# A change to a kernel

A Trainium2 kernel in raw Bass. Each change is traced through the code before it is run; then its result is given, and at the end why.

## The inputs

From the reference program:

~~~python
kernel_name = 'mk_flamingo_gated_d1_seqx_r8_c08aa6'
~~~

The reference program's inputs, by name, type and shape:

~~~text
x: float32 [128, 64, 128]
ctx_1024: float32 [128, 64, 128]
g_xattn: float32 [1]
g_ffn: float32 [1]
L0_ffn_router_w: float32 [8, 128]
L0_ffn_experts_bias: float32 [8]
L0_ffn_w1: float32 [8, 128, 256]
L0_ffn_w3: float32 [8, 128, 256]
L0_ffn_w2: float32 [8, 256, 128]
L0_ffn_sw1: float32 [1, 128, 256]
L0_ffn_sw3: float32 [1, 128, 256]
L0_ffn_sw2: float32 [1, 256, 128]
~~~

## The kernel

This version passes the check below. Parts that the changes do not touch are left out, as marked.

~~~python
import concourse.bass as bass
from concourse import mybir
from contextlib import ExitStack
def gated_attention_moe(nc, x, ctx_in, g_xattn, g_ffn, router_w, experts_bias, w1, w3, w2, sw1, sw3, sw2, out):
    fp32 = mybir.dt.float32
    bf16 = mybir.dt.bfloat16
    i32 = mybir.dt.int32
    ALU = mybir.AluOpType
    ACT = mybir.ActivationFunctionType
    X = mybir.AxisListType.X
    P = 128
    B, S, D = x.shape
    NH = 16
    HD = D // NH
    E, _, H = w1.shape
    HC = H // P
    K = 2
    T = 8
    TILE = [4, 8, 8, 8, 8, 8, 8, 8, 4]
    CHUNKS = len(TILE)
    OFF = [sum(TILE[:c]) for c in range(CHUNKS + 1)]
# ... lines 22 to 24 left out
    NEG = -1e30
    DW = D + 2
    SETS = [[0, 1, 2, 3], [4, 5, 6, 7], [8]]
    SET = {c: u for u, cs in enumerate(SETS) for c in cs}
    LAST = [cs[-1] for cs in SETS]
    SPAN = 128
    IDLE = (E - 1) * SPAN + 96
    ROUND = 12582912.0
# ... lines 33 to 35 left out
    DONE = [sure(c) - (sure(c - 1) if c and SET[c - 1] == SET[c] else 0) for c in range(CHUNKS)]
    MOST = max(DONE)
    assert MOST <= P
    QUAD = 2
    PLAIN = range(CHUNKS - 3, CHUNKS)
    SCALED = OFF[PLAIN[0]] // 2
    LATE = {c: 2 * sum(TILE[a] for a in PLAIN if a < c) for c in PLAIN}
    BY_ACT = [range(1, 9), range(7)]
    def tiles_of(w, c, act):
        return sum(TILE[a] for a in range(c) if (a in BY_ACT[w]) == act)
    def chunks_of(w, c, act):
        return sum((a in BY_ACT[w]) == act for a in range(c))
    YR, WR, XG, XN, XT, PR, PV = 6, 8, 16, 3, 1, 3, 6
    WIDTH = [(NH - g) * HD for g in range(NH)]
    ADDED = [[g for g in range(1, 8, 2)] for c in range(CHUNKS)]
    SUMMED = [[g for g in range(NH) if g not in some] for some in ADDED]
    SUMMED_LOW = [max(g for g in some if g < NH // 2) for some in SUMMED]
    def sums_to(c, g):
        return sum(map(len, SUMMED[:c])) + sum(a <= g for a in SUMMED[c])
    def adds_to(c, g):
        return sum(map(len, ADDED[:c])) + sum(a <= g for a in ADDED[c])
    HALF_D = D // 2
    HEADS = [(0, NH // 2, NH // 2), (NH // 2, NH, NH)]
    RPAIRS = [(c, r, min(2, n - r)) for c, n in enumerate(DONE) for r in range(0, n, 2)]
    RPAIR = {(c, r + a): i for i, (c, r, w) in enumerate(RPAIRS) for a in range(w)}
    BLOCK = {(c, r): b for b, (c, r) in enumerate((c, r) for c, n in enumerate(DONE) for r in range(n))}
    BLOCKS = list(BLOCK)
    SPAIRS = [(c, t) for c in range(CHUNKS) for t in range(0, TILE[c], 2)]
    HALF = T // 2
    HALVES = [TILE[c] // HALF for c in range(CHUNKS)]
    HALVED = [OFF[c] // HALF for c in range(CHUNKS + 1)]
# ... lines 67 to 76 stand in the diff
              ('act', 'chain'): 0.2, ('act', 'again'): 6.3, ('act', 'sil'): -1.4, ('act', 'xrT'): 4.1,
              ('act', 'yr'): -1.8, ('pe', 'sums'): 1.3, ('pe', 'chain'): 2.6, ('pe', 'turn'): 2.0,
              ('pe', 'upR'): 4.5, ('pe', 'upS'): 5.2, ('pe', 'down'): 2.9}
# ... lines 80 to 91 stand in the diff
        free["sp"] = 12.
        streams = {}
        def put(engine, name, key, dur, deps):
            streams.setdefault((engine, name), []).append((key, dur, deps))
        def waits(*keys):
            return [(k, HOP) for k in keys if k is not None]
        for c in range(CHUNKS):
            u, last, n = SET[c], c in LAST, TILE[c]
            halves = range(HALVES[c])
# ... lines 101 to 107 left out
            else:
                put("dve", "ln1a", ("ln1a", c), share_of(c, .05, 2.2), landed)
                put("dve", "ln1a", ("mom1", c), share_of(c, .4, 1.2), waits(("inv1", c - 1) if c else None))
# ... lines 111 to 117 left out
            for h in range(2):
                put("dve", "scores", ("max", c, h), share_of(c, .07, .55 + .55 * h), [])
            for h in range(2):
                put("dve", "scores", ("sub", c, h), share_of(c, .07, .58 + .55 * h),
                    waits(("pv", c - 1, NH - 1) if c else None, ("sum", c - 1, 1) if c else None))
            put("act", "exp", ("exp", c), share_of(c, 2.7, 1.6), waits(("sub", c, 1)))
            def after(c, g):
                return ("add", c, g) if g in ADDED[c] else ("SUM", c, g)
            for g in range(NH):
                past = (c, g - PV) if g >= PV else (c - 1, g - PV + NH)
                put("dve", "values", ("pv", c, g), diagonal(c, g),
                    waits(("exp", c), after(*past) if past[0] >= 0 else None))
                for a in (g - 1, g) if g == NH - 1 else (g - 1,):
                    if a in ADDED[c]:
                        put("dve", "values", ("add", c, a), diagonal(c, a), waits(("pv", c, a)))
# ... lines 133 to 139 stand in the diff
            put("dve", "chain", ("att", c), share_of(c, .25, 1.1),
                waits(("SUM", c, SUMMED[c][-1]), ("sum", c, 1)) +
                ([] if c < 2 else waits(("xo", OFF[c - 1] // 2 - 1)) if c - 2 in PLAIN else [(("res", c - 2), 6.)]))
            put("dve", "chain", ("x1", c), share_of(c, .12, 1.17), waits(("load", c)))
            if c in BY_ACT[1]:
                for q in range(n // 2):
                    put("act", "chain", ("nsum2", c, q), 1.0, waits(("x1", c)))
                for q in range(n // 2):
                    put("act", "chain", ("nsq2", c, q), 1.0 + .25 * (q == 0) + .25 * (2 * q + 2 == n), waits(("inv2", c - 1) if c else None))
            else:
                put("dve", "chain", ("ln2a", c), share_of(c, .05, 2.2), [])
                put("dve", "chain", ("mom2", c), share_of(c, .4, 1.2), waits(("inv2", c - 1) if c else None))
            summed = ("nsq2", c, n // 2 - 1) if c in BY_ACT[1] else ("mom2", c)
            put("pool", "inv2", ("inv2", c), 2.4, waits(summed, ("ln2c", c - 2, TILE[c - 2] // 2 - 1) if c > 1 else None))
            free_xn = []
            if c >= XN:
                free_xn = [(("scatter", c - XN, K * TILE[c - XN] // QUAD - 1), 3.)]
            for h in halves:
                put("act", "chain", ("ln2b", c, h), 1.6, waits(("inv2", c)) + free_xn)
            for h in halves:
                put("pe", "chain", ("turn", c, h), .6, waits(("ln2b", c, h), ("att", c)))
                put("act", "chain", ("turned", c, h), .6,
                    waits(("turn", c, h), ("upS", OFF[c - XT + 1] // 2 - 1) if c >= XT else None))
# ... lines 163 to 180 stand in the diff
                    put("dve", "mix", ("mix", c, h), share_of(c, .2, 1.28), [(("back", c), 5.), (("xo", OFF[c + 1] // 2 - 1), HOP)])
            else:
                put("pool", "residual", ("res", c), 1.3, waits(("xo", OFF[c + 1] // 2 - 1), ("ln2c", c, n // 2 - 1)))
                for k in range(K):
                    put("pool", "gather", ("acc", c, k), 1.6, [(("acc", c, 0), 5.)] if k else [(("res", c), 6.)] + [(("post", FINAL[u]), 3.)] + ([(("acc", c - 2, 1), 5.)] if c > 1 else []))
            put("sp", "result", ("result", c), .5,
# ... lines 187 to 193 stand in the diff
            put("pe", "turn", ("tr", i), .2 * w, [(("block", BLOCK[c, r + w - 1]), 3.2)] + waits(("xrT", i - 1) if i else None))
            put("act", "xrT", ("xrT", i), .19 + .08 * w, waits(("tr", i), ("upR", i - 3) if i >= 3 else None))
            put("pe", "upR", ("upR", i), 1.0 * w, [(("block", BLOCK[c, r + w - 1]), 3.8)] + waits(("xrT", i)))
            put("pool", "post", ("post", i), 1.35 * w, waits(("yr", i)))
        for j, (c, t) in enumerate(SPAIRS):
            put("pe", "upS", ("upS", j), 2.0, waits(("turned", c, HALVES[c] - 1)))
        def begin(engine, key, deps):
            if key[0] in ("upR", "upS") and len(seq) >= 2:
                deps = deps + waits(("eo", len(seq) - 2))
# ... lines 203 to 208 left out
        while any(streams.values()):
            best, heads = None, {}
            for (engine, name), tasks in streams.items():
                if tasks:
                    key, dur, deps = tasks[0]
                    at = begin(engine, key, deps)
                    if at is not None:
                        heads.setdefault(engine, []).append((at, name, key, dur))
            for engine, some in heads.items():
                soonest = min(h[0] for h in some)
                pick = min((h for h in some if h[0] <= soonest + AHEAD.get(h[1], .01)),
                           key=lambda h: (URG[engine, h[1]], h[0]))
                if best is None or pick[0] < best[1][0]:
                    best = engine, pick
            engine, (at, name, key, dur) = best
            streams[engine, name].pop(0)
            ends[key] = free[engine] = at + dur
            if key[0] in ("upR", "upS"):
# ... lines 227 to 230 left out
                put("act", "sil", ("sil", n), .06 + .25 * w, waits(key, ("eo", n - 2) if n >= 2 else None))
                put("dve", "eo", ("eo", n), .08 + .29 * w, waits(("sil", n), ("down", n - 2) if n >= 2 else None))
                put("pe", "down", ("down", n), .52 * w, waits(("eo", n), ("evac", n - 1) if n else None))
                if kind == "R":
                    put("act", "yr", ("yr", i), .33 * w, waits(("down", n)) + ([(("post", i - YR), 3.)] if i >= YR else []))
                elif i < SCALED:
                    put("act", "scaled", ("xo", i), .45, waits(("down", n)))
                else:
                    put("dve", "xo", ("xo", i), .48, waits(("down", n)))
# ... lines 240 to 257 left out
    def need(eng, sem, count):
        if count > 0:
            eng.wait_ge(sem, count)
# ... lines 261 to 264 left out
    rows_in = nc.dram_tensor("rows_in", [E * SPAN * P, DW], fp32, kind="Internal").ap()
# ... lines 266 to 274 left out
    with stack:
# ... lines 276 to 285 left out
        bias = sb("bias", [P, E])
        rev = sb("rev", [P, E])
        slot = sb("slot", [P, 1])
# ... lines 289 to 291 left out
        zero = sb("zero", [P, 2])
# ... lines 293 to 297 left out
        xt = sb("xt", [P, 2, T, D])
# ... lines 299 to 320 left out
        lg = sb("lg", [P, T, E])
        lg2 = sb("lg2", [P, T, E])
        eq = sb("eq", [P, T, E])
        key = sb("key", [P, T, E])
        oh = sb("oh", [P, K, T, E])
        mask = sb("mask", [P, T, E], bf16)
        m12 = sb("m12", [P, K, T])
        kk = sb("kk", [P, K, T])
        dd = sb("dd", [P, 2, T])
        posf = sb("posf", [P, T, E])
        posm = sb("posm", [P, K, T, E])
        posr = sb("posr", [P, K, T])
        idx = sb("idx", [P, 2, K, T], i32)
        cur = sb("cur", [P, E])
        front = sb("front", [P, E + 1])
        ahead = sb("ahead", [P, E])
        avail = sb("avail", [P, E])
        prefix = sb("prefix", [P, E + 1])
        origin = sb("origin", [P, E + 1])
        step = sb("step", [P, E])
        passed = sb("passed", [P, E])
        gone = sb("gone", [P, 1])
        upto = sb("upto", [P, E + 1])
        taken = sb("taken", [P, E])
        ones8 = sb("ones8", [P, E])
        table = sb("table", [P, CHUNKS], i32)
        rest = sb("rest", [P, len(SETS), E], i32)
        xr = sb("xr", [P, XG, DW])
        wq = sb("wq", [P, WR, 2 * H])
        xrT = sb("xrT", [P, 3, 2 * P])
        sil = sb("sil", [P, 2, HC, 2 * P])
        eo = sb("eo", [P, 2, HC, 2 * P])
        yr = sb("yr", [P, YR, 2, D])
        xo = sb("xo", [P, OFF[CHUNKS], D])
        ps_o = pb("ps_o", [P, T * D])
        ps_g = [pb(f"ps_g{n}", [P, 2, HC, 2 * P]) for n in range(2)]
        ps_r = pb("ps_r", [P, 512])
        ps_y = pb("ps_y", [P, 512])
        OUT = ps_o[:, :].rearrange("p (h t d) -> p h t d", h=2, t=T)
        TURN = ps_o[:, :].rearrange("p (t d) -> p t d", t=T)
        LOGIT = ps_o[:, 0:T * E].rearrange("p (t e) -> p t e", t=T)
        RANK = ps_o[:, T * E:2 * T * E].rearrange("p (t e) -> p t e", t=T)
# ... lines 363 to 369 stand in the diff
        s_sc = [s["sc0"], s["sc1"]]
        s_xl = [sem(f"s_xl{j}") for j in range(XG)]
        s_wq = [sem(f"s_wq{j}") for j in range(WR)]
        s_ys = [sem(f"s_ys{j}") for j in range(YR)]
        s_acc = [sem(f"s_acc{h}") for h in range(2)]
        s_back = {c: sem(f"s_back{c}") for c in PLAIN}
# ... lines 376 to 386 left out
        def final_posts(c):
            return [(j, max(i for i in range(FINAL[SET[c]] + 1) if i % YR == j)) for j in range(YR)]
# ... lines 389 to 393 left out
        def _(sp):
            def load(c):
# ... lines 396 to 399 left out
                sp.dma_start(xt[:, h, 0:TILE[c]], tokens(x_f, c)).then_inc(s_in[h], 16)
                sp.dma_start(ct[:, h, 0:TILE[c]], tokens(c_f, c)).then_inc(s_ct[h], 16)
            def block_in(b):
# ... lines 403 to 405 left out
                if r == 0:
                    sp.wait_ge(s["tab"], c + 1)
                at = sp.value_load(table[r:r + 1, c:c + 1], min_val=0, max_val=E * SPAN - 1)
                if b >= WR and (b == WR or RPAIR[BLOCKS[b - WR]] > RPAIR[BLOCKS[b - WR - 1]]):
                    sp.wait_ge(s["gu"], PLACE["R", RPAIR[BLOCKS[b - WR]]] + 1)
                sp.dma_start(wq[:, b % WR], wall[bass.ds(at >> 7, 1)].rearrange("e p h -> p (e h)")).then_inc(s_wq[b % WR], 16)
                if r == 0:
                    sp.wait_ge(s_sc[c % 2], SCATTERED[c])
                    if c in LAST:
                        sp.wait_ge(s["zeroed"], 16 * (1 + E * (SET[c] + 1)))
                if b >= XG and (b == XG or RPAIR[BLOCKS[b - XG]] > RPAIR[BLOCKS[b - XG - 1]]):
                    before = RPAIR[BLOCKS[b - XG]]
# ... lines 418 to 424 stand in the diff
            def back(c):
                sp.wait_ge(s["o"], sums_to(CHUNKS - 1, NH))
                for j, last in final_posts(c):
                    sp.wait_ge(s_ys[j], 16 * posted(last))
                for k in range(K):
                    sp.dma_start(late(c, k).rearrange("p t d -> p (t d)"), results_of(c, k)).then_inc(s_back[c], 16)
            def result(c):
                if c in PLAIN:
                    sp.wait_ge(s["mix"], 4 * (c - PLAIN[0] + 1))
                else:
                    sp.wait_ge(s_acc[c % 2], 16 * K * (c // 2 + 1))
                sp.dma_start(tokens(o_f, c), xo[:, OFF[c]:OFF[c + 1]]).then_inc(s["out"], 16)
            load(0)
            sp.dma_start(rw[:], router_w).then_inc(s["small"], 16)
            sp.dma_start(bias[:], experts_bias.partition_broadcast(P)).then_inc(s["small"], 16)
# ... lines 440 to 451 left out
            sp.dma_start(rows_in[IDLE * P:(IDLE + E) * P].rearrange("(n p) d -> p n d", p=P),
                         empty[:].unsqueeze(1).broadcast_to([P, E, DW])).then_inc(s["zeroed"], 16)
# ... lines 454 to 464 left out
            sp.wait_ge(s["out"], 16 * (CHUNKS + 1))
        @block.gpsimd
        def _(pool):
# ... lines 468 to 471 left out
            nc.gpsimd.memset(ones8[:], 1.0).then_inc(s["cst"], 1)
            nc.gpsimd.memset(prefix[:], 0.0).then_inc(s["cst"], 1)
            nc.gpsimd.memset(mhalf[:], -0.5).then_inc(s["cst"], 1)
            nc.gpsimd.memset(zero[:], 0.0).then_inc(s["cst"], 1)
# ... lines 476 to 484 left out
            nc.gpsimd.memset(front[:, E:E + 1], float(IDLE)).then_inc(s["cst"], 1)
            pool.wait_ge(s["ident0"], 3)
            nc.gpsimd.iota(empty_i[:, D + 1:DW], pattern=[[1, 1]], base=TRASH, channel_multiplier=1).then_inc(s["ident"], 1)
# ... lines 488 to 507 left out
            def scatter(c, q):
                n = TILE[c]
                if q == 0:
                    if c >= XN:
                        pool.wait_ge(s_sc[(c - XN) % 2], SCATTERED[c - XN])
                    nc.gpsimd.iota(xn2_i[:, c % XN, :, 0:n, D + 1], pattern=[[n * P, K], [1, n]], base=K * OFF[c] * P,
                                   channel_multiplier=n).then_inc(s["dest"], 1)
                    if c > 1:
                        pool.wait_ge(s_sc[c % 2], SCATTERED[c - 2])
                    pool.wait_ge(s["pos"], c + 1)
                    pool.wait_ge(s["share"], K * (c + 1))
                    pool.wait_ge(s["xnc"], OFF[c + 1])
                    pool.wait_ge(s["dest"], c + 1)
                    if SET[c] and c == SETS[SET[c]][0]:
                        pool.wait_ge(s["zeroed"], 16 * (1 + E * SET[c]))
# ... lines 523 to 529 left out
            def post(i):
                c, r, w = RPAIRS[i]
                pool.wait_ge(s["yev"], i + 1)
# ... lines 533 to 536 left out
            def residual(c):
                pool.wait_ge(s["scaled"], OFF[c + 1] // 2)
                pool.wait_ge(s["x1"], c + 1)
                need(pool, s["res"], 16 * c)
                pool.dma_start(xo[:, OFF[c]:OFF[c + 1]].rearrange("p t d -> p (t d)"),
                               x1[:, c % 2, 0:TILE[c]].rearrange("p t d -> p (t d)"), accum_op=ALU.add).then_inc(s["res"], 16)
            def accumulate(c, k):
                if k == 0:
                    pool.wait_ge(s["res"], 16 * (c + 1))
# ... lines 546 to 562 left out
        def _(dve):
            nc.vector.memset(sc[:], NEG).then_inc(s["route"], 1)
            dve.wait_ge(s["cst"], 11)
            dve.wait_ge(s["ident"], 3)
            dve.wait_ge(s["route"], 1)
            R0 = 1
            def norm_stats(w, c):
                src = xt if w == 0 else x1
# ... lines 571 to 576 left out
                for t in range(TILE[c]):
                    nc.vector.bn_stats(stats[w][:, t, :], src[:, c % 2, t, :]).then_inc(s[f"stats{w}"], 1)
            def moment(w, c):
# ... lines 580 to 585 left out
                nc.vector.tensor_scalar(ve[w][:, 0:n], moments[w][:, 0:n, 1], EPS, None, ALU.add).then_inc(s[f"nmean{w}"], 1)
                nc.vector.tensor_scalar(nmean[w][:, 0:n], moments[w][:, 0:n, 0], -1.0, None, ALU.mult)\
                    .then_inc(s[f"nmean{w}"], 1)
            def over_e(ap):
                return ap.unsqueeze(2).broadcast_to([P, ap.shape[1], E])
            def attend(name, m, g):
                n = TILE[m]
                ch = ct[:, m % 2, 0:n]
                if name in ("max", "sub", "sum"):
                    lo, hi, wide = HEADS[g]
                    part = (slice(None), slice(0, n), slice(lo, hi), slice(0, wide))
                    some = (slice(None), slice(0, n), slice(lo, hi))
                if name == "qk":
                    if g < NH:
# ... lines 600 to 603 left out
                        nc.vector.tensor_tensor(tiled(diag(prod, PR, m, g), n), xn1[:, 0:n, g * HD:], ch[:, :, 0:WIDTH[g]],
                                                ALU.mult).then_inc(s["qk"], 1)
                    if g > 0:
                        dve.wait_ge(s["qk"], NH * m + g)
                        nc.vector.tensor_reduce(sc[:, 0:n, g - 1:NH, g - 1], paired(diag(prod, PR, m, g - 1), n), X,
                                                ALU.add).then_inc(s["score"], 1)
                elif name == "max":
                    dve.wait_ge(s["score"], NH * (m + 1))
                    nc.vector.reduce_max(mx[some], sc[part], X).then_inc(s["mx"], 1)
                elif name == "sub":
                    dve.wait_ge(s["mx"], 2 * m + g + 1)
                    need(dve, s["pv"], NH * m)
                    nc.vector.tensor_tensor(ex[part], sc[part],
                                            mx[some].unsqueeze(3).broadcast_to([P, n, hi - lo, wide]),
                                            ALU.subtract).then_inc(s["sub"], 1)
                elif name == "sum":
                    dve.wait_ge(s["exp"], 2 * m + g + 1)
                    nc.vector.reduce_sum(sm[some], ex[part], X).then_inc(s["sum"], 1)
                    if g == 1:
                        dve.wait_ge(s["sum"], 2 * m + 2)
                        nc.vector.reciprocal(rs[:, 0:n], sm[:, 0:n]).then_inc(s["rs"], 1)
                elif name == "pv":
                    if g == 0:
                        dve.wait_ge(s["exp"], 2 * m + 2)
                    if NH * m + g >= PV:
                        c0, g0 = divmod(NH * m + g - PV, NH)
                        if g0 in ADDED[c0]:
                            dve.wait_ge(s["add"], adds_to(c0, g0))
                        else:
                            dve.wait_ge(s["o"], sums_to(c0, g0))
                    nc.vector.tensor_tensor(paired(diag(pv, PV, m, g), n),
                                            ex[:, 0:n, g:NH, g].unsqueeze(3).broadcast_to([P, n, NH - g, HD]),
                                            by_head(ch)[:, :, 0:NH - g, :], ALU.mult).then_inc(s["pv"], 1)
            def add(m, g):
                n = TILE[m]
# ... lines 639 to 660 stand in the diff
                        nc.vector.tensor_scalar(half_tg[:, 0:1], tg[:, 1:2], -0.5, None, ALU.mult).then_inc(s["halves"], 1)
                        nc.vector.tensor_scalar(half_tg[:, 1:2], tg[:, 1:2], 0.5, None, ALU.mult).then_inc(s["halves"], 1)
                    dve.wait_ge(s["rs"], c + 1)
                    if c > 1 and c - 2 in PLAIN:
                        dve.wait_ge(s["sh"], OFF[c - 1] // 2 - SCALED)
                    elif c > 1:
                        dve.wait_ge(s["res"], 16 * (c - 1))
                    for half in range(2):
                        some = slice(half * NH // 2, (half + 1) * NH // 2)
                        dve.wait_ge(s["o"], sums_to(c, (NH // 2 - 1, NH)[half]))
                        nc.vector.tensor_tensor(by_head(x1[:, h, 0:n])[:, :, some], by_head(OUT[:, half, 0:n]),
                                                rs[:, 0:n, some].unsqueeze(3).broadcast_to([P, n, NH // 2, HD]), ALU.mult)\
                            .then_inc(s["att"], 1)
                elif unit == "x1":
                    dve.wait_ge(s["att"], 2 * (c + 1))
                    nc.vector.scalar_tensor_tensor(x1[:, h, 0:n], x1[:, h, 0:n], tg[:, 0:1], xt[:, h, 0:n], ALU.mult,
# ... lines 677 to 732 stand in the diff
                if n >= 2 and not on_pe(("down", n - 2), up_unit(n)):
                    dve.wait_ge(s["y"], n - 1)
                nc.vector.tensor_tensor(eo[:, n % 2, :, 0:w], sil[:, n % 2, :, 0:w], ps_g[n % 2][:, 1, :, 0:w],
                                        ALU.mult).then_inc(s["eo"], 1)
            def shared(j):
                c, t = SPAIRS[j]
                dve.wait_ge(s["y"], PLACE["S", j] + 1)
                nc.vector.scalar_tensor_tensor(xo[:, OFF[c] + t:OFF[c] + t + 2], tiled(ps_y[:, 0:2 * D], 2), tg[:, 1:2],
                                               x1[:, c % 2, t:t + 2], ALU.mult, ALU.add).then_inc(s["sh"], 1)
            def mix(c, h):
                m, n = 4 * (c - PLAIN[0]) + 2 * h, TILE[c]
                part = slice(h * n // 2, (h + 1) * n // 2)
                dve.wait_ge(s_back[c], 16 * K)
                nc.vector.tensor_tensor(late(c, 0)[:, part], late(c, 0)[:, part], late(c, 1)[:, part], ALU.add)\
                    .then_inc(s["mix"], 1)
                dve.wait_ge(s["sh"], OFF[c + 1] // 2 - SCALED)
                dve.wait_ge(s["mix"], m + 1)
                whole = xo[:, OFF[c] + part.start:OFF[c] + part.stop]
                nc.vector.tensor_tensor(whole, whole, late(c, 0)[:, part], ALU.add)\
                    .then_inc(s["mix"], 1)
            for unit in ORDER["dve"]:
                if unit[0] == "ln1a":
                    norm_stats(0, unit[1])
                elif unit[0] in ("mom1", "mom2"):
                    moment(int(unit[0] == "mom2"), unit[1])
                elif unit[0] in ("qk", "max", "sub", "sum", "pv"):
                    attend(*unit)
                elif unit[0] == "add":
                    add(*unit[1:])
                elif unit[0] == "eo":
# ... lines 763 to 770 stand in the diff
                    finish(*unit)
        @block.scalar
        def _(act):
            act.dma_start(gate[:, 0:1], g_xattn.partition_broadcast(P)).then_inc(s["gates"], 16)
            act.dma_start(gate[:, 1:2], g_ffn.partition_broadcast(P)).then_inc(s["out"], 16)
            act.wait_ge(s["gates"], 16)
            act.wait_ge(s["out"], 16)
            nc.scalar.activation(tg[:], gate[:], ACT.Tanh).then_inc(s["tanh"], 1)
            act.wait_ge(s["rwt"], 1)
            nc.scalar.copy(rwT[:], ps_r[:, 0:E]).then_inc(s["rwtc"], 1)
            def normalise(w, c, ts, copy=0):
                dst = xn1[:] if w == 0 else xn2[:, c % XN, copy, :, 0:D]
                src = xt if w == 0 else x1
                act.wait_ge(s[f"shift{w}"], c + 1)
                for t in ts:
                    nc.scalar.activation(dst[:, t], src[:, c % 2, t], ACT.Identity, bias=shift[w][:, c % 2, t:t + 1],
                                         scale=rstd[w][:, c % 2, t:t + 1]).then_inc(s["xnc" if copy else f"xn{w}"], 1)
            def summed(w, c, q):
                src = xt if w == 0 else x1
# ... lines 790 to 794 left out
                for t in range(2 * q, 2 * q + 2):
                    nc.scalar.activation(junk[w][:, t], src[:, c % 2, t], ACT.Copy, accum_out=sums[w][:, t:t + 1]).then_inc(s[f"sum{w}"], 1)
            def squared(w, c, q):
                src, n = xt if w == 0 else x1, TILE[c]
                if q == 0:
                    act.wait_ge(s[f"sum{w}"], tiles_of(w, c + 1, True))
                    need(act, s[f"shift{w}"], c)
# ... lines 802 to 810 left out
            def finish(unit, c, q=0):
# ... lines 812 to 814 left out
                elif unit == "exp":
                    for g, (lo, hi, wide) in enumerate(HEADS):
                        act.wait_ge(s["sub"], 2 * c + g + 1)
                        part = (slice(None), slice(0, TILE[c]), slice(lo, hi), slice(0, wide))
                        nc.scalar.activation(ex[part], ex[part], ACT.Exp, scale=SCALE).then_inc(s["exp"], 1)
# ... lines 820 to 827 left out
                elif unit == "turned":
                    if c >= XT:
                        act.wait_ge(s["gu"], PLACE["S", OFF[c - XT + 1] // 2 - 1] + 1)
                    act.wait_ge(s["xnt"], OFF[c] + HALF * (q + 1))
                    part = slice(q * HALF, (q + 1) * HALF)
                    nc.scalar.copy(xnT[:, c % XT, part], TURN[:, part]).then_inc(s["xntc"], 1)
                elif unit == "tanh":
                    act.wait_ge(s["d"], c + 1)
                    need(act, s["share"], K * c)
                    nc.scalar.activation(dd[:, 1, 0:TILE[c]], dd[:, 0, 0:TILE[c]], ACT.Tanh, scale=0.5).then_inc(s["th"], 1)
                elif unit == "share":
                    if c == 0:
                        act.wait_ge(s["halves"], 2)
                    act.wait_ge(s["th"], c + 1)
                    for k in range(K):
                        nc.scalar.activation(xn2[:, c % XN, k, 0:TILE[c], D], dd[:, 1, 0:TILE[c]], ACT.Identity,
                                             bias=half_tg[:, 1:2], scale=half_tg[:, k:k + 1]).then_inc(s["share"], 1)
            def gated(n):
                w = P * rows_of(n)
                act.wait_ge(s["gu"], n + 1)
                nc.scalar.activation(sil[:, n % 2, :, 0:w], ps_g[n % 2][:, 0, :, 0:w], ACT.Silu).then_inc(s["sil"], 1)
            def turned(i):
                c, r, w = RPAIRS[i]
                act.wait_ge(s["xt"], i + 1)
                if i >= 3 and not on_pe(("upR", i - 3), ("tr", i)):
                    act.wait_ge(s["gu"], PLACE["R", i - 3] + 1)
                nc.scalar.copy(xrT[:, i % 3, 0:w * P], ps_r[:, 0:w * P]).then_inc(s["turned"], 1)
            def scaled(j):
                c, t = SPAIRS[j]
                act.wait_ge(s["y"], PLACE["S", j] + 1)
                nc.scalar.activation(xo[:, OFF[c] + t:OFF[c] + t + 2], tiled(ps_y[:, 0:2 * D], 2), ACT.Copy, scale=tg[:, 1:2])\
                    .then_inc(s["scaled"], 1)
            def results(i):
                c, r, w = RPAIRS[i]
                act.wait_ge(s["y"], PLACE["R", i] + 1)
                need(act, s_ys[i % YR], 16 * posted(i - YR) if i >= YR else 0)
# ... lines 864 to 866 left out
                last.then_inc(s["yev"], 1)
            for unit in ORDER["act"]:
                if unit[0] == "sil":
                    gated(unit[1])
                elif unit[0] == "xrT":
                    turned(unit[1])
                elif unit[0] == "yr":
                    results(unit[1])
                elif unit[0] == "xo":
                    scaled(unit[1])
# ... lines 877 to 883 left out
        def _(pe):
            pe.wait_ge(s["ident"], 3)
            pe.wait_ge(s["cst"], 11)
            pe.wait_ge(s["small"], 32)
            nc.tensor.transpose(ps_r[:, 0:E], rw[:], ident[0:E, 0:E]).then_inc(s["rwt"], 1)
            pe.wait_ge(s["rwtc"], 1)
# ... lines 890 to 896 stand in the diff
                    pe.wait_ge(s["pv"], NH * m + g + 1)
                products = tiled(diag(pv, PV, m, g), TILE[m])
                split = max(HALF_D - g * HD, 0)
                if split:
                    last = nc.tensor.matmul(OUT[:, 0, 0:TILE[m], g * HD:], ident[:], products[:, :, 0:split],
                                            start=(g == 0), stop=(g == SUMMED_LOW[m]))
                last = nc.tensor.matmul(OUT[:, 1, 0:TILE[m], max(g * HD - HALF_D, 0):], ident[:], products[:, :, split:],
# ... lines 904 to 910 left out
            def logit(c):
                pe.wait_ge(s["xntc"], HALVED[c + 1])
                for t in range(TILE[c]):
                    last = nc.tensor.matmul(LOGIT[:, t], xnT[:, c % XT, t], rwT[:], start=True, stop=True)
                last.then_inc(s["logit"], 1)
            def rank(c):
                n = TILE[c]
                pe.wait_ge(s["mask"], c + 1)
                nc.tensor.matmul(RANK[:, 0:n], below[:], mask[:, 0:n], start=True, stop=False)
                for d in range(1, n):
                    nc.tensor.matmul(RANK[:, d:n], ones[:], mask[:, 0:n - d], start=False, stop=(d == n - 1))
                for t in range(n):
                    last = nc.tensor.matmul(COUNT, ones[:], mask[:, t], start=(t == 0), stop=(t == n - 1))
                last.then_inc(s["rank"], 1)
            def turn_rows(i):
# ... lines 926 to 931 left out
                last.then_inc(s["xt"], 1)
            def up_shared(j):
# ... lines 934 to 939 left out
                if n >= 2 and not on_pe(("down", n - 2), ("upS", j)):
                    pe.wait_ge(s["eo"], n - 1)
# ... lines 942 to 944 left out
                last.then_inc(s["gu"], 1)
            def up_routed(i):
                c, r, w = RPAIRS[i]
                n = PLACE["R", i]
                if i + 1 == len(RPAIRS) or not on_pe(("tr", i + 1), ("upR", i)):
                    pe.wait_ge(s["turned"], i + 1)
                if n >= 2 and not on_pe(("down", n - 2), ("upR", i)):
                    pe.wait_ge(s["eo"], n - 1)
# ... lines 953 to 959 left out
                last.then_inc(s["gu"], 1)
            which = {}
            def look_up(i):
                c, r, w = RPAIRS[i]
                if r == 0:
                    pe.wait_ge(s["tab"], c + 1)
                for a in range(w):
                    which[c, r + a] = pe.value_load(table[r + a:r + a + 1, c:c + 1], min_val=0, max_val=E * SPAN - 1) >> 7
            def down(n):
                kind, i = SEQ[n]
                pe.wait_ge(s["eo"], n + 1)
                if n > 0:
                    past, j = SEQ[n - 1]
                    if past == "S" and j < SCALED:
                        pe.wait_ge(s["scaled"], j + 1)
                    elif past == "S":
                        pe.wait_ge(s["sh"], j + 1 - SCALED)
                    else:
                        pe.wait_ge(s["yev"], j + 1)
# ... lines 979 to 1029 left out
~~~

## The check

Each version is built for the chip and then run in the instruction-level simulator with its race detector on. The run must end, and the outputs must be finite and agree with the reference within bounds. A version can fail by a data race, a semaphore race, a deadlock, NaN or inf, wrong values, a read of memory that it has not written, or a refusal by the build. The simulator fills memory that was never written with NaN and refuses most reads of bytes that still belong to an earlier tile.

## Change 1, to the kernel above

~~~diff
--- before.py
+++ after.py
@@ -67,10 +67,14 @@
     FINAL = {u: RPAIR[LAST[u], DONE[LAST[u]] - 1] for u in range(len(SETS))}
     def posted(i):
         return sum(w for j, (c, r, w) in enumerate(RPAIRS[:i + 1]) if j % YR == i % YR)
+    TOPS, POSS, TABLE = 14, 4, 8
+    PLACED = 11
+    TABS = [PLACED * c for c in range(CHUNKS + 1)]
+    URGENT = (0, 1, CHUNKS - 2, CHUNKS - 1)
     def planned():
         URG = {('sp', 'load'): 2.4, ('sp', 'result'): 3.3, ('sp', 'block'): 7.0, ('sp', 'zero'): 3.9,
               ('sp', 'back'): 0.5, ('dve', 'ln1a'): 5.8, ('dve', 'scores'): 4.1, ('dve', 'values'): -0.4,
-              ('dve', 'sum'): -0.4, ('dve', 'chain'): -0.3, ('dve', 'eo'): -1.0, ('dve', 'xo'): -1.9,
+              ('dve', 'sum'): -0.4, ('dve', 'chain'): -0.3, ('dve', 'slow'): -0.2, ('dve', 'eo'): -1.0, ('dve', 'xo'): -1.9,
               ('dve', 'mix'): -0.6, ('dve', 'tab'): 1.1, ('pool', 'inv1'): 4.9, ('pool', 'inv2'): 1.3,
               ('pool', 'scatter'): 1.1, ('pool', 'post'): 6.1, ('pool', 'gather'): 5.8, ('act', 'nsum'): 5.4,
               ('act', 'scaled'): 0.3, ('pool', 'residual'): 2.5, ('act', 'ln1b'): -1.0, ('act', 'exp'): 4.9,
@@ -80,12 +84,14 @@
         AHEAD = {'tr': 0.8, 'sil': 0.4, 'eo': 0.2, 'upR': 3.0, 'inv2': 0.4, 'scatter': 0, 'down': 0, 'upS': 1.5,
                 'scores': 1.5, 'gather': 0, 'block': 0, 'chain': 0.4, 'turn': 0, 'post': 3.0, 'back': 3.0, 'exp': 0,
                 'ln1b': 0.4, 'sums': 0, 'inv1': 0.2, 'sum': 0.4, 'ln1a': 1.5, 'residual': 0.8, 'result': 0.8,
-                'values': 0.4, 'tab': 0, 'xrT': 3.0}
+                'values': 0.4, 'tab': 0, 'slow': 0, 'xrT': 3.0}
         HOP = .15
         def diagonal(c, g):
             return TILE[c] * WIDTH[g] / 960 + .06
         def summing(c, g):
             return sum(max(.3, w * TILE[c] * .00172 + .05) for w in ((HALF_D, WIDTH[g] - HALF_D) if g < NH // 2 else (WIDTH[g],)) if w)
+        def chain_of(c):
+            return "chain" if c in URGENT else "slow"
         def share_of(c, fixed, whole):
             return fixed + whole * TILE[c] / T
         ends, free, order, seq = {}, {}, {}, []
@@ -133,7 +139,7 @@
                 if g in SUMMED[c]:
                     put("pe", "sums", ("SUM", c, g), summing(c, g),
                         waits(("add", c, g + 1) if g + 1 in ADDED[c] else ("pv", c, g), ("att", c - 1) if c else None,
-                              ("tab", c - 1) if c else None))
+                              ("tab", c - 1, 0) if c else None))
             for h in range(2):
                 put("dve", "sum", ("sum", c, h), share_of(c, .1 + .1 * h, .65 + 1.35 * h),
                     waits(("exp", c), ("att", c - 1) if c else None))
@@ -163,18 +169,22 @@
             put("pe", "chain", ("logit", c), share_of(c, .05, 1.9), waits(("turned", c, HALVES[c] - 1)))
             for q in range(n // 2):
                 put("act", "again", ("ln2c", c, q), .8, waits(("inv2", c)) + free_xn)
-            put("dve", "chain", ("top1", c), share_of(c, 1.1, .4), waits(("logit", c)))
-            put("dve", "chain", ("top2", c), share_of(c, 1.4, .45), [])
-            put("act", "chain", ("tanh", c), .25, waits(("top2", c)))
-            put("act", "chain", ("share", c), .45, free_xn)
-            put("pe", "chain", ("rank", c), share_of(c, .15, .28), waits(("top2", c)))
-            put("dve", "chain", ("pos", c), share_of(c, .8, .5), waits(("rank", c)))
-            put("dve", "tab", ("tab", c), 2.5, waits(("pos", c)))
+            for i in range(TOPS):
+                put("dve", chain_of(c), ("top", c, i), .065 + .067 * n / T, (waits(("logit", c)) if i == 0 else
+                    [(("top", c, i - 1), .12)]) + (waits(("tab", c - 1, 0), ("pos", c - 1, POSS - 1)) if i == 0 and c else []))
+            put("act", "chain", ("tanh", c), .25, waits(("top", c, TOPS - 1)))
+            put("act", "chain", ("share", c), .55, free_xn)
+            put("pe", "chain", ("rank", c), share_of(c, .13, .28), waits(("top", c, TOPS - 2)))
+            for i in range(POSS):
+                put("dve", chain_of(c), ("pos", c, i), .065 + .1 * n / T, [(("pos", c, i - 1), .12)] if i else
+                    waits(("rank", c), ("tab", c - 1, PLACED - 1) if c else None))
+            for i in range(PLACED):
+                put("dve", "tab", ("tab", c, i), .08, [(("tab", c, i - 1), .12)] if i else waits(("pos", c, 0)))
             if last:
-                put("sp", "zero", ("zero", u), 8.8, waits(("tab", c)))
+                put("sp", "zero", ("zero", u), 8.8, waits(("tab", c, PLACED - 1)))
             for q in range(K * n // QUAD):
                 put("pool", "scatter", ("scatter", c, q), (1.0 if q == 0 else 0) + 1.45 * QUAD,
-                    waits(("pos", c), ("share", c), ("ln2c", c, n // 2 - 1)))
+                    waits(("pos", c, POSS - 1), ("share", c), ("ln2c", c, n // 2 - 1)))
             if c in PLAIN:
                 put("sp", "back", ("back", c), 1.0, [(("post", FINAL[u]), 3.)] + waits(("SUM", CHUNKS - 1, SUMMED[-1][-1])))
                 for h in range(2):
@@ -187,7 +197,7 @@
                 waits(("mix", c, 1)) if c in PLAIN else [(("acc", c, 1), 5.)])
         for b, (c, r) in enumerate(BLOCKS):
             put("sp", "block", ("block", b), 1.5,
-                waits(("tab", c), ("zero", SET[c]) if c in LAST else None) + [(("scatter", c, K * TILE[c] // QUAD - 1), 2.)] +
+                waits(("tab", c, TABLE), ("zero", SET[c]) if c in LAST else None) + [(("scatter", c, K * TILE[c] // QUAD - 1), 2.)] +
                 (waits(("upR", RPAIR[BLOCKS[b - WR]])) if b >= WR else []) +
                 ([(("post", RPAIR[BLOCKS[b - XG]]), 2.5)] if b >= XG else []))
         for i, (c, r, w) in enumerate(RPAIRS):
@@ -363,7 +373,7 @@
         COUNT = ps_o[:, 2 * T * E:2 * T * E + E]
         names = ("small w wall cst ident0 ident gates tanh rwt rwtc in0 in1 ct0 ct1 stats0 stats1 moments0 moments1 nmean0 nmean1 rstd0 rstd1 shift0 "
                  "shift1 xn0 xn1 qk scatter_pause score mx sub exp sum rs pv o att x1 add xnt xntc xnc logit "
-                 "route d th share mask rank pos dest tab rest zeroed sc0 sc1 gu sil eo y xt turned yev sh mix out halves sum0 sum1 mean0 mean1 sq0 sq1 ve0 ve1 scaled res").split()
+                 "route d th share mask rank pos dest tab tabs zeroed sc0 sc1 gu sil eo y xt turned yev sh mix out halves sum0 sum1 mean0 mean1 sq0 sq1 ve0 ve1 scaled res").split()
         s = {n: sem("s_" + n) for n in names}
         s_in = [s["in0"], s["in1"]]
         s_ct = [s["ct0"], s["ct1"]]
@@ -418,7 +428,8 @@
                     sp.wait_ge(s_ys[before % YR], 16 * posted(before))
                 sp.dma_start(xr[:, b % XG], rows_in[bass.ds(at * P, P)]).then_inc(s_xl[b % XG], 16)
             def zero(u):
-                sp.wait_ge(s["rest"], u + 1)
+                sp.wait_ge(s["tabs"], TABS[LAST[u]] + 9)
+                sp.wait_ge(s["zeroed"], 16 * (1 + E * u))
                 for e in range(E):
                     at = sp.value_load(rest[0:1, u, e:e + 1], min_val=0, max_val=(E * SPAN - 1) * P)
                     sp.dma_start(rows_in[bass.ds(at, P)], empty[:]).then_inc(s["zeroed"], 16)
@@ -639,22 +650,11 @@
                 dve.wait_ge(s["pv"], NH * m + g + 1)
                 into = tiled(diag(pv, PV, m, g - 1), n)[:, :, HD:]
                 nc.vector.tensor_tensor(into, into, tiled(diag(pv, PV, m, g), n), ALU.add).then_inc(s["add"], 1)
-            LINKS = 12
-            PLACED = 14
+            CHAIN = 15
             def finish(unit, c):
                 h = c % 2
                 n = TILE[c]
                 tiles = slice(0, n)
-                base = R0 + (LINKS + PLACED) * c
-                def link(ins, n):
-                    ins.then_inc(s["route"], 1)
-                    dve.wait_ge(s["route"], base + n)
-                def top(k, src):
-                    link(nc.vector.reduce_max(m12[:, k, 0:n], src[:, 0:n], X), 2 + 6 * k)
-                    link(nc.vector.tensor_tensor(eq[:, 0:n], src[:, 0:n], over_e(m12[:, k, 0:n]), ALU.is_equal), 3 + 6 * k)
-                    link(nc.vector.tensor_tensor(key[:, 0:n], eq[:, 0:n], rev[:].unsqueeze(1).broadcast_to([P, n, E]), ALU.mult), 4 + 6 * k)
-                    link(nc.vector.reduce_max(kk[:, k, 0:n], key[:, 0:n], X), 5 + 6 * k)
-                    link(nc.vector.tensor_tensor(oh[:, k, tiles], key[:, 0:n], over_e(kk[:, k, 0:n]), ALU.is_equal), 6 + 6 * k)
                 if unit == "att":
                     if c == 0:
                         dve.wait_ge(s["tanh"], 1)
@@ -677,56 +677,96 @@
                                                    ALU.add).then_inc(s["x1"], 1)
                 elif unit == "ln2a":
                     norm_stats(1, c)
-                elif unit == "top1":
+            def top(c, i):
+                n = TILE[c]
+                tiles = slice(0, n)
+                dve.wait_ge(s["route"], R0 + CHAIN * c + min(i, 12))
+                if i == 0:
                     if c == 0:
                         dve.wait_ge(s["small"], 32)
                     dve.wait_ge(s["logit"], c + 1)
-                    link(nc.vector.tensor_tensor(lg[:, 0:n], LOGIT[:, 0:n], bias[:].unsqueeze(1).broadcast_to([P, n, E]), ALU.add), 1)
-                    top(0, lg)
-                elif unit == "top2":
-                    link(nc.vector.scalar_tensor_tensor(lg2[:, 0:n], oh[:, 0, tiles], NEG, lg[:, 0:n], ALU.mult, ALU.add), 7)
-                    top(1, lg2)
-                    nc.vector.tensor_tensor(mask[:, tiles], oh[:, 0, tiles], oh[:, 1, tiles], ALU.add).then_inc(s["mask"], 1)
+                    made = nc.vector.tensor_tensor(lg[:, 0:n], LOGIT[:, 0:n], bias[:].unsqueeze(1).broadcast_to([P, n, E]), ALU.add)
+                elif i == 6:
+                    made = nc.vector.scalar_tensor_tensor(lg2[:, 0:n], oh[:, 0, tiles], NEG, lg[:, 0:n], ALU.mult, ALU.add)
+                elif i == 12:
+                    made = nc.vector.tensor_tensor(mask[:, tiles], oh[:, 0, tiles], oh[:, 1, tiles], ALU.add)
+                    made.then_inc(s["mask"], 1)
+                    return
+                elif i == 13:
                     need(dve, s["th"], c)
                     nc.vector.tensor_tensor(dd[:, 0, 0:n], m12[:, 1, 0:n], m12[:, 0, 0:n], ALU.subtract).then_inc(s["d"], 1)
-            def place(unit, c):
-                n, base = TILE[c], R0 + (LINKS + PLACED) * c + LINKS
-                def link(ins, n):
-                    ins.then_inc(s["route"], 1)
-                    dve.wait_ge(s["route"], base + n)
-                if unit == "pos":
+                    return
+                else:
+                    k, step_ = divmod(i - 1, 6)
+                    src = lg2 if k else lg
+                    if step_ == 0:
+                        made = nc.vector.reduce_max(m12[:, k, 0:n], src[:, 0:n], X)
+                    elif step_ == 1:
+                        made = nc.vector.tensor_tensor(eq[:, 0:n], src[:, 0:n], over_e(m12[:, k, 0:n]), ALU.is_equal)
+                    elif step_ == 2:
+                        made = nc.vector.tensor_tensor(key[:, 0:n], eq[:, 0:n], rev[:].unsqueeze(1).broadcast_to([P, n, E]), ALU.mult)
+                    elif step_ == 3:
+                        made = nc.vector.reduce_max(kk[:, k, 0:n], key[:, 0:n], X)
+                    else:
+                        made = nc.vector.tensor_tensor(oh[:, k, tiles], key[:, 0:n], over_e(kk[:, k, 0:n]), ALU.is_equal)
+                made.then_inc(s["route"], 1)
+            def pos(c, i):
+                n = TILE[c]
+                dve.wait_ge(s["route"], R0 + CHAIN * c + 12 + i)
+                if i == 0:
                     dve.wait_ge(s["rank"], c + 1)
-                    link(nc.vector.tensor_tensor(posf[:, 0:n], RANK[:, 0:n], cur[:].unsqueeze(1).broadcast_to([P, n, E]),
-                                                 ALU.add), 1)
-                    link(nc.vector.tensor_tensor(posm[:, :, 0:n], oh[:, :, 0:n],
-                                                 posf[:, 0:n].unsqueeze(1).broadcast_to([P, K, n, E]), ALU.mult), 2)
-                    link(nc.vector.reduce_sum(posr[:, :, 0:n], posm[:, :, 0:n], X), 3)
+                    need(dve, s["tabs"], TABS[c])
+                    nc.vector.tensor_tensor(posf[:, 0:n], RANK[:, 0:n], cur[:].unsqueeze(1).broadcast_to([P, n, E]),
+                                            ALU.add).then_inc(s["route"], 1)
+                elif i == 1:
+                    nc.vector.tensor_tensor(posm[:, :, 0:n], oh[:, :, 0:n],
+                                            posf[:, 0:n].unsqueeze(1).broadcast_to([P, K, n, E]), ALU.mult).then_inc(s["route"], 1)
+                elif i == 2:
+                    nc.vector.reduce_sum(posr[:, :, 0:n], posm[:, :, 0:n], X).then_inc(s["route"], 1)
+                else:
                     if c > 1:
                         dve.wait_ge(s_sc[c % 2], SCATTERED[c - 2])
                     nc.vector.tensor_scalar(idx[:, c % 2, :, 0:n], posr[:, :, 0:n], float(P), None, ALU.mult).then_inc(s["pos"], 1)
-                    return
-                link(nc.vector.tensor_tensor(cur[:], cur[:], COUNT, ALU.add), 4)
-                part = (0.5 if c in LAST else -0.5) * (P - 1) / P
-                link(nc.vector.scalar_tensor_tensor(ahead[:], cur[:], part, front[:, 0:E], ALU.add, ALU.subtract), 5)
-                link(nc.vector.tensor_scalar(avail[:], ahead[:], ROUND, ROUND, ALU.add, ALU.subtract), 6)
-                link(nc.vector.tensor_tensor_scan(prefix[:, 1:E + 1], ones8[:], avail[:], 0.0, ALU.mult, ALU.add), 7)
-                link(nc.vector.tensor_tensor(origin[:], front[:], prefix[:], ALU.subtract), 8)
-                link(nc.vector.tensor_tensor(step[:], origin[:, 1:E + 1], origin[:, 0:E], ALU.subtract), 9)
-                link(nc.vector.scalar_tensor_tensor(passed[:], prefix[:, 1:E + 1], slot[:, 0:1], step[:], ALU.is_le, ALU.mult), 10)
-                link(nc.vector.reduce_sum(gone[:], passed[:], X), 11)
-                nc.vector.tensor_scalar(table[:, c:c + 1], gone[:], origin[:, 0:1], slot[:, 0:1], ALU.add, ALU.add)\
-                    .then_inc(s["tab"], 1)
-                if c in LAST:
-                    nc.vector.tensor_scalar(rest[:, SET[c]], cur[:], float(P), None, ALU.mult).then_inc(s["rest"], 1)
-                    link(nc.vector.tensor_tensor(front[:, 0:E], front[:, 0:E], avail[:], ALU.add), 12)
-                    dve.wait_ge(s["rest"], SET[c] + 1)
-                    nc.vector.tensor_copy(cur[:], front[:, 0:E]).then_inc(s["route"], 1)
-                    nc.vector.tensor_copy(taken[:], avail[:]).then_inc(s["route"], 1)
-                    dve.wait_ge(s["route"], base + 14)
-                else:
-                    link(nc.vector.tensor_scalar(upto[:], prefix[:], float(DONE[c]), None, ALU.min), 12)
-                    link(nc.vector.tensor_tensor(taken[:], upto[:, 1:E + 1], upto[:, 0:E], ALU.subtract), 13)
-                    link(nc.vector.tensor_tensor(front[:, 0:E], front[:, 0:E], taken[:], ALU.add), 14)
+            def tab(c, i):
+                if i == 0:
+                    dve.wait_ge(s["route"], R0 + CHAIN * c + 13)
+                else:
+                    dve.wait_ge(s["tabs"], TABS[c] + i)
+                if i == 0:
+                    made = nc.vector.tensor_tensor(cur[:], cur[:], COUNT, ALU.add)
+                elif i == 1:
+                    part = (0.5 if c in LAST else -0.5) * (P - 1) / P
+                    made = nc.vector.scalar_tensor_tensor(ahead[:], cur[:], part, front[:, 0:E], ALU.add, ALU.subtract)
+                elif i == 2:
+                    made = nc.vector.tensor_scalar(avail[:], ahead[:], ROUND, ROUND, ALU.add, ALU.subtract)
+                elif i == 3:
+                    made = nc.vector.tensor_tensor_scan(prefix[:, 1:E + 1], ones8[:], avail[:], 0.0, ALU.mult, ALU.add)
+                elif i == 4:
+                    made = nc.vector.tensor_tensor(origin[:], front[:], prefix[:], ALU.subtract)
+                elif i == 5:
+                    made = nc.vector.tensor_tensor(step[:], origin[:, 1:E + 1], origin[:, 0:E], ALU.subtract)
+                elif i == 6:
+                    made = nc.vector.scalar_tensor_tensor(passed[:], prefix[:, 1:E + 1], slot[:, 0:1], step[:], ALU.is_le, ALU.mult)
+                elif i == 7:
+                    made = nc.vector.reduce_sum(gone[:], passed[:], X)
+                elif i == 8:
+                    nc.vector.tensor_scalar(table[:, c:c + 1], gone[:], origin[:, 0:1], slot[:, 0:1], ALU.add, ALU.add)\
+                        .then_inc(s["tab"], 1)
+                    if c in LAST:
+                        made = nc.vector.tensor_scalar(rest[:, SET[c]], cur[:], float(P), None, ALU.mult)
+                    else:
+                        made = nc.vector.tensor_scalar(upto[:], prefix[:], float(DONE[c]), None, ALU.min)
+                elif i == 9:
+                    if c in LAST:
+                        made = nc.vector.tensor_tensor(front[:, 0:E], front[:, 0:E], avail[:], ALU.add)
+                    else:
+                        made = nc.vector.tensor_tensor(taken[:], upto[:, 1:E + 1], upto[:, 0:E], ALU.subtract)
+                else:
+                    if c in LAST:
+                        made = nc.vector.tensor_copy(cur[:], front[:, 0:E])
+                    else:
+                        made = nc.vector.tensor_tensor(front[:, 0:E], front[:, 0:E], taken[:], ALU.add)
+                made.then_inc(s["tabs"], 1)
             def inner(n):
                 w = P * rows_of(n)
                 dve.wait_ge(s["sil"], n + 1)
@@ -763,8 +803,12 @@
                     inner(unit[1])
                 elif unit[0] == "xo":
                     shared(unit[1])
-                elif unit[0] in ("pos", "tab"):
-                    place(*unit)
+                elif unit[0] == "top":
+                    top(*unit[1:])
+                elif unit[0] == "pos":
+                    pos(*unit[1:])
+                elif unit[0] == "tab":
+                    tab(*unit[1:])
                 elif unit[0] == "mix":
                     mix(*unit[1:])
                 else:
@@ -890,7 +934,7 @@
             def attend(m, g):
                 if g == 0 and m > 0:
                     pe.wait_ge(s["att"], 2 * m)
-                    pe.wait_ge(s["tab"], m)
+                    pe.wait_ge(s["tabs"], TABS[m - 1] + 1)
                 if g + 1 in ADDED[m]:
                     pe.wait_ge(s["add"], adds_to(m, g + 1))
                 else:
~~~

### Trace

1. The hunks, in order.
- Constants `TOPS, POSS, TABLE = 14, 4, 8`, `PLACED = 11`, `TABS[c] = 11c`, `URGENT = (0, 1, 7, 8)`; new planner stream `slow` in `URG` and `AHEAD`; `chain_of`.
- Planner: `SUM` depends on `("tab", c-1, 0)`; `top`, `pos`, `tab` become one unit per instruction, but for `tab` 8, which holds two; `zero`, `scatter`, `block` dependencies now name a step.
- Semaphore `rest` replaced by `tabs`.
- `zero(u)`: waits on `tabs` and `zeroed`; reads `rest`.
- `CHAIN = 15`; new `top`, `pos`, `tab` over `lg, lg2, eq, key, oh, mask, m12, kk, dd, posf, posm, posr, idx, cur, front, prefix, taken, table, rest` and `LOGIT`, `RANK`, `COUNT` in `ps_o`; the last-chunk copy into `taken` is gone.
- DVE dispatch of the new units.
- PE `attend`: waits `tabs >= TABS[m-1] + 1` in place of `tab >= m`.

2. Planner keys. `("dve","slow")` is in `URG`; the keys `("tab", c, 8)`, `("tab", c, 10)`, `("pos", c, 3)`, `("top", c, 12)` and `("top", c, 13)` are all put. The assembly of `ORDER` is left out.

3. `route` counts. The memset gives 1. `top` increments at i = 0..11 (12), `pos` at i = 0..2 (3): 15 per chunk, equal to `CHAIN`. `tab` no longer increments `route`. Chunk 0: `top` i waits 1+i; i = 12 and 13 wait 13; `pos` waits 13, 14, 15, 16; the chunk ends at 16, which `top(1, 0)` waits for. Chunk 4: base 61, end 76. Chunk 8: base 121, end 136. Can another chunk's increments meet a wait? `top(c,0)` is planned after `("pos", c-1, POSS-1)`, also across `chain` and `slow`, so `route` rises in chunk order.

4. `tabs` counts. Eleven increments per chunk; `tab(c,i)` waits `11c + i` for i ≥ 1. `tab(c,0)` follows `pos(c,0)`, which waits `tabs >= TABS[c]`, so chunks do not mix. `tab(c,0)` waits `route >= 15c + 14`, the end of `pos(c,0)`, which closes the write of `cur` after its read into `posf`. In a last chunk, i = 8 reads `cur` into `rest`, i = 9 updates `front`, i = 10 overwrites `cur` after `tabs >= 11c + 10`. Both hazards are ordered. Operands and engines are those of the removed lines; each has at most one PSUM input. In last chunks `taken` loses its write, and its only printed reader, non-last i = 10, follows its own write at i = 9.

5. Neighbours at i = 8 and later chunks. The `table` instruction increments `tab`, not `tabs`, and reads `gone`, `origin`. The next writes of these are `tab(c+1, 4)` and `(c+1, 7)`. The old code had the same unwaited read followed by waits on later DVE instructions; here `tabs >= 11c + 9` comes from the instruction issued right behind it, and the Trainium skill, "PSUM — Partial Sum Buffer", states that the VectorE queue is strict FIFO. The same shape holds for `m12` read at `top` 13 and `posr` read at `pos` 3.

6. PSUM `ps_o`. `LOGIT`, `RANK` and `COUNT` lie at the front of `ps_o`, which `OUT` also covers. PE `attend(m, 0)` waits `tabs >= 11(m-1) + 1`: for m = 1 that is 1, for m = 8 it is 78, the end of `cur + COUNT`. That instruction waited on `pos(c,0)`, the only reader of `RANK`, and `LOGIT` is read earlier at `top` 0. No later `tab` step touches PSUM. `rank(c)` waits `mask`, raised at `top` 12 after `route >= 15c + 13`, and `pos(c,0)` waits `rank`. The bank is handed over cleanly. `mask` is rewritten at `top(c+1, 12)`, long after `rank >= c+1` was seen on DVE.

7. Deadlock on `top(c,0)`. `logit(c)` follows `att(c)`, `SUM(c)` and so `tab(c-1,0)`; the planned order honours the same edges. `dve.wait_ge(s_sc[c % 2], SCATTERED[c-2])` at `pos` 3 has no planner edge, but scatter(c-2) needs only `pos`, `share`, `xnc` of c-2 and `zeroed`; `zero` needs `tab(LAST, 8)`, which `pos(c,0)` has already waited for. No cycle shows in the printed lines.

8. `zero(u)`, the `rest` read. `tabs >= TABS[LAST[u]] + 9` is 42, 86, 97 for LAST = 3, 7, 8: the ninth increment, from the write of `rest[:, SET[c]]`. Closed.

9. `zero(u)`, the new wait `zeroed >= 16(1 + E·u)`: 16 for u = 0, 16(1+E) for u = 1, 16(1+2E) for u = 2. These are the full totals of every DMA issued on `zeroed` before it: the IDLE fill, then E per set. The wait is met, and it keeps batches apart on the semaphore. The Trainium skill, "DMA: Bandwidth & Descriptors", warns that two DMAs in flight on one semaphore can fill each other's count. Pool's `zeroed >= 16(1 + E·SET[c])` at c = 4 and 8 could meet zero(SET[c]) increments only after the earlier total is complete, by this wait.

10. Does zeroing race with scatter or block loads in `rows_in`? Old `zero(u)` waited `rest`, raised after `pos` and the table of chunk LAST; the new wait is the same instruction. One difference: `tab(c, ·)` now depends on `pos(c,0)` only, so `rest` can be ready before `pos(c,3)` writes `idx`. Zeroing writes rows from `cur·P`, past every position scattered in the set, so the rows are disjoint from the set's scatters; the next set's scatter waits `zeroed`, and `block_in` waits `16(1 + E(SET+1))` for last chunks.

11. Waits lost with the removed blocks. `pos` 3 increments `pos`, not `route`. `tab(c,0)` formerly came after `pos` 3 and its `s_sc` wait; it touches no `idx`. `top(c+1, 5)` rewrites `oh[:, 0]` after `route >= 15(c+1) + 6`, past `pos(c,1)`. `dd[:, 0]` keeps `need(th, c)`. `front` and `cur` are read in chunk c+1 only after `tabs >= TABS[c+1]`. `table[:, c]` keeps `tab >= c+1` for SP and PE.

12. A changed schedule. The new durations reorder units on all engines, so waits that held through the old order (buffers `xn2`, `xnT`, `sil`, `eo`, `ps_r`, guarded by `on_pe` and by lines left out) are exercised in a new order. `gated(n)` has no own wait on `eo`; PE's wait on `eo >= n-1` supplies it, in `upR`/`upS` or in a `down(n-2)` planned ahead of them. Some of the remaining guards are in lines left out.

13. Weighing. No fault certain on every schedule was found. Possible ones, in order: a race or deadlock exposed by the new planned order in unprinted guards; the detector's view of the unwaited same-engine reads of step 5. The riskiest new access is PE writing `OUT` over `COUNT` and `RANK`, closed by `pe.wait_ge(s["tabs"], TABS[m - 1] + 1)`. The version is expected to pass.

Verdict before the run: it passes the check (chance of passing: 66 in 100).

### Result

The version passed the check.

## Why change 1 passed

A near version failed with a data race:

~~~text
RaceCondition: Single-core race (core 0)
WRITE(rows_in) without proper synchronization with prior op WRITE(rows_in) that updates s_zeroed to 160, but this WRITE only waited on s_zeroed >= 144. Both are SDMA packets (numbered per (queue, engine) ring, over the whole run, in the order their producers registered them): prior is packets on HWDGE queue of SP (qSPDynamicHW) engines 0,1,2,3,4,5,6,7,8,9,10,11,12,13,14,15 (#222 on engine 0); current is packets on HWDGE queue of SP (qSPDynamicHW) engines 0,1,2,3,4,5,6,7,8,9,10,11,12,13,14,15 (#238 on engine 0): the two DMAs spray these bytes over their engines differently (or the simulator doe [cut]
[cut]
~~~

From that version to this one:

~~~diff
--- before.py
+++ after.py
@@ -430,4 +430,5 @@
             def zero(u):
                 sp.wait_ge(s["tabs"], TABS[LAST[u]] + 9)
+                sp.wait_ge(s["zeroed"], 16 * (1 + E * u))
                 for e in range(E):
                     at = sp.value_load(rest[0:1, u, e:e + 1], min_val=0, max_val=(E * SPAN - 1) * P)
~~~

The weak place is `zero(u)`, whose E DMAs write `empty` over `rows_in[bass.ds(at, P)]`. The message gives E = 8, since 144 = 16·(1 + 8). The IDLE fill brings `zeroed` to 16, `zero(0)` to 144, `zero(1)` to 160 through 272. The prior write at 160 is therefore the first DMA of `zero(1)`. The later write is likely from `zero(2)`; the message does not name it.

The two can share rows. `zero(1)` covers P rows from `cur·P`, past the rounded `front` where set 2 starts, and `zero(2)` starts there plus one chunk's count. SP had seen only 144, the wait in `block_in` for chunk 3, so `zero(2)` was likely issued before chunk 7's wait for 272. In the kernel before the change, that wait likely came first in SP's order (that kernel passes the check; its planned order is not printed).

The rule, from the message: two DMA writes to the same bytes must be ordered, here by a wait on the first one's full count. The Trainium skill, "DMA: Bandwidth & Descriptors", agrees that a shared queue does not order DMAs. The line `sp.wait_ge(s["zeroed"], 16 * (1 + E * u))` asks for 272 at u = 2, which covers 160 in any planned order.

On a chip. No chip run of this version is shown, and a pass in the simulator leaves that open.

The trace in hindsight. Step 9 held the deciding line but gave a side reason: it treated the `zeroed` wait as keeping semaphore counts apart, not as ordering overlapping writes of `zero(1)` and `zero(2)`. Step 10 tested zeroing against scatters and block loads, not against other zeroing. Step 13 ranked the `ps_o` handover riskiest.

Step 7 is false in "needs only `pos`, `share`, `xnc` of c-2 and `zeroed`": `scatter` also waits on `dest`, `s_sc[(c - XN) % 2]` and `s_sc[c % 2]`. The counts of steps 3, 4, 6, 8 and 11 recompute correctly.

Steps 2 and 12 rested on left-out lines. The pass settles the doubts of steps 5 and 12 for the simulator and this schedule only.

To carry over. When a change reorders a planned queue that issues DMAs to data-dependent DRAM rows, check each pair of batches that can write the same rows for a wait on the earlier batch's full semaphore count, placed in the later batch itself rather than in another unit of the queue.
